# A change to a kernel

A Trainium2 kernel in Tile. Each change is traced through the code before it is run; then its result is given, and at the end why.

## The inputs

The reference program's inputs, by name, type and shape:

~~~text
x: float32 [4, 512, 512]
ctx_1024: float32 [4, 512, 256]
mask_BxS2_bf1: bool [4, 512]
L0_attn_Wq_w: float32 [512, 512]
L0_attn_Wq_b: float32 [512]
L0_attn_Wk_w: float32 [32, 512]
L0_attn_Wk_b: float32 [32]
L0_attn_Wv_w: float32 [32, 512]
L0_attn_Wv_b: float32 [32]
L0_xattn_Wq: float32 [128, 256]
L0_xattn_bq: float32 [128]
L0_xattn_Wk: float32 [128, 256]
L0_xattn_bk: float32 [128]
L0_ffn_gate_up_packed: int32 [2816, 64]
L0_ffn_gate_up_scales: float16 [4, 2816]
L0_ffn_down_packed: int32 [512, 176]
L0_ffn_down_scales: float16 [11, 512]
L1_attn_Wqkv_w: float32 [1536, 512]
L1_attn_Wqkv_b: float32 [1536]
L1_attn_out_w: float32 [512, 512]
L1_attn_out_b: float32 [512]
L1_xattn_Wq: float32 [512, 2048]
L1_xattn_Wk: float32 [256, 1024]
L1_xattn_Wv: float32 [256, 1024]
L1_xattn_Wo: float32 [2048, 512]
L1_ffn_Wr: float32 [32, 512]
L1_ffn_U: float32 [32, 512, 16]
L1_ffn_V: float32 [32, 16, 512]
L1_ffn_attr: float32 [32, 32]
L1_ffn_Wa: float32 [1, 32]
~~~

## The kernel

This version passes the check below. Parts that the changes do not touch are left out, as marked.

~~~python
# ... lines 1 to 3 stand in the diff
import concourse.tile as tile
from concourse import mybir
from concourse.masks import make_identity
from concourse._compat import with_exitstack
F32 = mybir.dt.float32
F32R = mybir.dt.float32r
F16 = mybir.dt.float16
BF16 = mybir.dt.bfloat16
U16 = mybir.dt.uint16
# ... lines 13 to 16 left out
AX = mybir.AxisListType
P = 128
NB = 4
S = 512
D = 512
QT = S // P
KC = D // P
NH = 16
HD = 32
HG = P // HD
CD = 256
CC = CD // P
FI = 1408
NI = FI // P
XH = 128
NS = 32
R = 16
LN_EPS = 1e-5
RMS_EPS = 1e-6
BIG = 1e30
TBUFS = 57
WBUFS = 11
# ... lines 39 to 46 stand in the diff
    nc = tc.nc
    PSUM = bass.MemoryType.PSUM
    base = ctx.enter_context(tc.tile_pool(name="base", bufs=1))
    small = ctx.enter_context(tc.tile_pool(name="small", bufs=4))
# ... lines 51 to 57 stand in the diff
            nc.sync.dma_start(x[:, b * QT + t, :], a["x"][b, t * P : (t + 1) * P, :])
    cols = base.tile([P, 19], F32, name="cols")
    nc.scalar.dma_start(cols, a["cols"])
    mask8 = base.tile([P, NB * QT], U8, name="mask8")
    nc.scalar.dma_start(mask8, a["mask_col"])
    ident = base.tile([P, P], F32, name="ident")
    make_identity(nc, ident)
    identr = base.tile([P, P], F32R, name="identr")
    nc.vector.tensor_copy(identr, ident)
    ones = base.tile([P, HD], F32, name="ones")
    nc.gpsimd.memset(ones, 1.0)
    mhalf = base.tile([P, QT], F32, name="mhalf")
    nc.gpsimd.memset(mhalf, -0.5)
    shift = base.tile([P, 1], I32, name="shift")
    nc.gpsimd.iota(shift, pattern=[[0, 1]], base=0, channel_multiplier=1)
    nc.vector.tensor_scalar(shift, shift, 3, 2, ALU.bitwise_and, ALU.logical_shift_left)
    nc.vector.tensor_scalar(shift, shift, 12, None, ALU.bitwise_xor)
    desc_i = base.tile([P, NS], I32, name="desc_i")
    nc.gpsimd.iota(desc_i, pattern=[[-1, NS]], base=NS, channel_multiplier=0)
    desc = base.tile([P, NS], F32, name="desc")
    nc.vector.tensor_copy(desc, desc_i)
# ... lines 79 to 87 stand in the diff
        return tp_.tile(list(shape), dt, tag="t", name=name)
# ... lines 89 to 95 stand in the diff
                dst, lhsT=l, rhs=r, start=start and i == 0, stop=stop and i == len(pairs) - 1
            )
    def three(dst, pairs, start=True, stop=True):
        got = []
        for (lh, ll), (rh, rl) in pairs:
            got += [(lh, rh), (lh, rl), (ll, rh)]
# ... lines 102 to 141 stand in the diff
    def chunks(w):
        return w.rearrange("(c p) o -> p c o", p=P)
    def layernorm_T(t0, t1, b, before=None):
        st = {"hT": [None] * KC, "h": [None] * QT}
        def stats(t):
            if t == 0:
                st["mv"] = small.tile([P, QT, 2], F32, name="mv")
            s6 = small.tile([P, 6], F32, name="s6")
            nc.vector.bn_stats(s6, x[:, b * QT + t, :])
            nc.vector.bn_aggr(st["mv"][:, t, :], s6)
        def rstd():
            var = small.tile([P, QT], F32, name="var")
            nc.vector.tensor_scalar(var, st["mv"][:, :, 1], LN_EPS, None, ALU.add)
            st["rstd"] = small.tile([P, QT], F32, name="rstd")
            inv_sqrt(st["rstd"], var)
        def norm(t):
            h = st["h"][t] = T(name="h")
            nc.vector.tensor_scalar(
                h,
                x[:, b * QT + t, :],
                st["mv"][:, t, 0:1],
                st["rstd"][:, t : t + 1],
                ALU.subtract,
                ALU.mult,
            )
        def turn(c):
            tp = psum("pj")
            for t in range(QT):
# ... lines 170 to 178 stand in the diff
        cT = []
        def load(c):
# ... lines 181 to 187 stand in the diff
    def project(t0, t1, w, hT, n, done, tag="pj"):
        def whole():
            p = psum(tag)
# ... lines 191 to 207 stand in the diff
            sc = psum("sc")
# ... lines 209 to 229 stand in the diff
            nc.tensor.matmul(
                st,
                lhsT=keys(h)[0 : M0 + 2, tok(k)],
                rhs=u["qs"][h][0 : M0 + 2, :],
                start=True,
# ... lines 235 to 246 stand in the diff
            for h in range(HG):
                nc.tensor.matmul(
                    u["po"][h * HD : (h + 1) * HD, :],
                    lhsT=values(h, k),
                    rhs=u["pT"][k, h],
# ... lines 252 to 348 stand in the diff
            o = slice(j * FI + i * P, j * FI + (i + 1) * P)
            for c in range(KC):
                nc.sync.dma_start(
                    w[:, c * P : (c + 1) * P],
                    a["gu_packed"][c * HD : (c + 1) * HD, o]
                    .unsqueeze(1)
                    .to_broadcast([HD, 4, P]),
                )
            nc.sync.dma_start(
                sc.rearrange("p (c o) -> p c o", c=KC),
                a["gu_scales"][:, o].unsqueeze(0).to_broadcast([P, KC, P]),
            )
        else:
            nc.sync.dma_start(
                w,
# ... lines 364 to 387 stand in the diff
        t0 = now + b * per
        cT = context(t0 - 1.7 * per, b)
        u = {"qk": [None] * 2, "at": [None] * QT, "aT": [None] * QT}
        def both(pq, j, u=u):
            u["qk"][j] = pair(name="qk")
            split(u["qk"][j], pq, cols[:, 5 + j : 6 + j])
        for j in range(2):
            project(
                t0 - (1.35 - 0.15 * j) * per,
                t0 - (1.2 - 0.15 * j) * per,
                lambda k, j=j: wx(slice(k * 2 * P + j * P, k * 2 * P + (j + 1) * P)),
                cT,
                CC,
                lambda pq, j=j, both=both: both(pq, j),
            )
        def energies(t, u=u):
            sc = psum("sc")
            three(sc, [(at(u["qk"][0], ALL, tok(t)), at(u["qk"][1]))])
            nm = small.tile([P, 1], F32, name="nmx")
            nc.vector.tensor_reduce(nm, sc, AX.X, ALU.max, negate=True)
            e = u["at"][t] = T(name="at")
            den = small.tile([P, 1], F32, name="den")
            nc.scalar.activation(e, sc, AF.Exp, bias=nm, accum_out=den)
            rec = small.tile([P, 1], F32, name="rec")
            nc.vector.reciprocal(rec, den)
            nc.vector.tensor_scalar(e, e, rec, None, ALU.mult)
        def turn(k, u=u):
            tp = psum("st")
            for t in range(QT):
                nc.tensor.transpose(tp[:, tok(t)], u["at"][t][:, k * P : (k + 1) * P], ident)
            u["aT"][k] = pair(name="aT")
            split(u["aT"][k], tp)
        put(t0 - 0.9 * per, t0 - 0.5 * per, [lambda t=t, f=energies: f(t) for t in range(QT)])
# ... lines 421 to 427 stand in the diff
    now += NB * per
    per = PER_FF
    for b in range(NB):
        tb = now + b * (NI * per + GAP_FF)
        hT = layernorm_T(tb - 14, tb - 2, b)
        v = {}
        def inner(i, ws, hT=hT):
            st = {}
            def silu(pg):
                st["g"] = T(name="sg")
                nc.scalar.activation(st["g"], pg, AF.Silu, scale=4.0)
            def times(pu):
# ... lines 440 to 453 stand in the diff
            project(
                t0,
                t0 + per / 2,
                lambda k, w=ws[0]: w(slice(k * P, (k + 1) * P)),
                hT,
                KC,
                silu,
                tag="sc",
            )
            project(
                t0 + per / 2,
                t0 + per,
                lambda k, w=ws[1]: w(slice(k * P, (k + 1) * P)),
                hT,
                KC,
                times,
                tag="pj",
# ... lines 471 to 477 stand in the diff
            ss = small.tile([P, QT], F32, name="ss")
            for t in range(QT):
                sq = T(name="sq")
                nc.scalar.activation(sq, y[t], AF.Square, accum_out=ss[:, t : t + 1])
            ms = small.tile([P, QT], F32, name="ms")
            nc.vector.tensor_scalar(ms, ss, 1.0 / D, RMS_EPS / 256, ALU.mult, ALU.add)
            rr = small.tile([P, QT], F32, name="rr")
            inv_sqrt(rr, ms)
# ... lines 486 to 493 stand in the diff
    bias_row = {}
    def load_bias():
        bias_row["t"] = T(name="outb")
# ... lines 497 to 504 stand in the diff
        put(tb + 0.1 * per, tb + 2 * per, [lambda t=t, f=add_bias: f(t) for t in range(QT)])
        wv = [
            weight(
                tb + (0.9 + 0.1 * c) * per,
                ("v1", c),
                a["wqkv1"][c * P : (c + 1) * P, 2 * D : 3 * D],
                keep=True,
            )
            for c in range(KC)
        ]
        v = {}
        def values(k, v=v, hT=hT, wv=wv):
            pv = psum("pj")
            three(pv, [(at(hT[c], ALL, tok(k)), wv[c]()) for c in range(KC)])
            v[k] = T(name="v")
            nc.scalar.copy(v[k], pv)
        put(tb + 1.35 * per, tb + 2.0 * per, [lambda k=k, f=values: f(k) for k in range(QT)])
        oT = []
        for c in range(KC):
            t0 = now + (4 * b + c) * per
            u = {}
# ... lines 526 to 532 stand in the diff
                    keep=True,
                )
# ... lines 535 to 565 stand in the diff
                u,
# ... lines 567 to 572 stand in the diff
            weight(te - 12 + c, ("o1", c), a["wout1"][c * P : (c + 1) * P, :], keep=True)
            for c in range(KC)
        ]
        def project_out(t, b=b, oT=oT, wo=wo):
            po = psum("pj")
            three(po, [(at(oT[c], ALL, tok(t)), wo[c]()) for c in range(KC)])
            add_to_x(b * QT + t, po)
        put(te, te + 0.7 * per, [lambda t=t, f=project_out: f(t) for t in range(QT)])
    now += 16 * per
    per = PER_X1
    now += GAP_X1
    for b in range(NB):
        tb = now + NH * b * per
        cT = context(tb - 3.2 * per, b)
        hT = layernorm_T(tb - 1.9 * per, tb - 1.1 * per, b)
        mk = {}
        def mask_row(b=b, mk=mk):
            m8 = T(U8, name="m8")
            nc.sync.dma_start(m8, a["mask_row"][b : b + 1, :].to_broadcast([P, S]))
            mk["b"] = T(name="mb")
            nc.vector.tensor_scalar(mk["b"], m8, -1.0, BIG, ALU.add, ALU.mult)
        put(tb - 2 * per, tb - 2 * per, [mask_row])
        for g in range(4):
            tg = tb + 4 * g * per
            kv = {"k": [None] * 2, "v": [None] * 2}
            wk = weight(
                tg - 3.2 * per,
                ("xk", g),
                chunks(a["xwk1"][:, 2 * g * XH : 2 * (g + 1) * XH]),
                CC,
                keep=True,
            )
            wv = weight(
                tg - 2.6 * per,
                ("xv", g),
                chunks(a["xwv1"][:, 2 * g * XH : 2 * (g + 1) * XH]),
                CC,
                keep=True,
            )
            def keyed(pk, j, kv=kv):
                kv["k"][j] = pair(name="kT")
                split(kv["k"][j], pk)
            for j in range(2):
                project(
                    tg - (1.9 - 0.3 * j) * per,
                    tg - (1.6 - 0.3 * j) * per,
                    lambda k, j=j, wk=wk: wk(slice(k * 2 * XH + j * XH, k * 2 * XH + (j + 1) * XH)),
                    cT,
                    CC,
                    lambda pk, j=j, f=keyed: f(pk, j),
                )
            def values(k, kv=kv, cT=cT, wv=wv, b=b):
# ... lines 625 to 639 left out
            oT = []
            for i in range(4):
                h = 4 * g + i
                t0 = tg + i * per
                wq = weight(
# ... lines 645 to 648 left out
                    keep=True,
# ... lines 650 to 662 left out
                def score(t, u=u, kv=kv, i=i, mk=mk):
                    sc = psum("sc")
                    three(sc, [(at(u["q"], ALL, tok(t)), at(kv["k"][i // 2]))])
                    pe = u["pe"][t] = T(name="pe")
                    nm = small.tile([P, 1], F32, name="nmc", bufs=6)
# ... lines 668 to 670 left out
                    nms = small.tile([P, 1], F32, name="nmsc", bufs=6)
# ... lines 672 to 677 left out
                def scale(t, u=u):
# ... lines 679 to 682 left out
                def turn(k, u=u):
                    tp = psum("st")
                    for t in range(QT):
                        nc.tensor.transpose(
                            tp[:, tok(t)], u["pe"][t][:, k * P : (k + 1) * P], ident
                        )
                    u["pT"][k] = pair(name="pT")
                    split(u["pT"][k], tp)
                def weigh(k, u=u, kv=kv, i=i, oT=oT):
                    if k == 0:
                        u["po"] = psum("acc")
                    n0 = (i // 2) * XH
                    three(
                        u["po"],
                        [(at(kv["v"][k // 2], ALL, k % 2, slice(n0, n0 + XH)), at(u["pT"][k]))],
# ... lines 698 to 700 left out
                    if k == QT - 1:
                        o = pair(name="o")
                        split(o, u["po"])
                        oT.append(o)
                put(t0, t0 + per, [lambda t=t, f=score: f(t) for t in range(QT)])
                put(
                    t0 + 0.15 * per, t0 + 1.15 * per, [lambda t=t, f=scale: f(t) for t in range(QT)]
                )
                put(t0 + 1.25 * per, t0 + 1.75 * per, [lambda k=k, f=turn: f(k) for k in range(QT)])
                put(t0 + 1.6 * per, t0 + 2.2 * per, [lambda k=k, f=weigh: f(k) for k in range(QT)])
            te = tg + 5.5 * per
            wo = [
                weight(
# ... lines 714 to 716 left out
                    keep=True,
# ... lines 718 to 720 left out
            def project_out(t, b=b, oT=oT, wo=wo):
                po = psum("pj")
                three(po, [(at(oT[i], ALL, tok(t)), wo[i]()) for i in range(4)])
                add_to_x(b * QT + t, po)
            put(te, te + 2 * per, [lambda t=t, f=project_out: f(t) for t in range(QT)])
    now += NB * NH * per
    per = PER_R1
    now += GAP_R1
    r1 = {}
    def prepare():
        at_ = small.tile([P, NS * 32 + 32], F32, name="at_", bufs=1)
        nc.sync.dma_start(at_, a["attr"].to_broadcast([P, NS * 32 + 32]))
        at3 = at_[:, 0 : NS * 32].rearrange("p (s e) -> p s e", s=NS)
        nc.vector.tensor_tensor(
            at3, at3, at_[:, NS * 32 :].unsqueeze(1).to_broadcast([P, NS, 32]), ALU.mult
        )
        az = small.tile([P, NS], F32, name="az", bufs=1)
        nc.vector.tensor_reduce(az, at3, AX.X, ALU.add)
        r1["aw"] = small.tile([P, NS], F32, name="aw", bufs=1)
        nc.scalar.activation(r1["aw"], az, AF.Sigmoid)
        wrs = small.tile([P, KC, NS], F32, name="wrs", bufs=1)
        nc.sync.dma_start(wrs, chunks(a["wr1"]))
# ... lines 743 to 749 stand in the diff
    ]
    wrv = [
        weight(now - 6 + 2 * c, ("rv1", c), a["wrv1"][c * P : (c + 1) * P, :]) for c in range(KC)
    ]
    def wide(t1):
        return t1.unsqueeze(2).to_broadcast([P, QT, NS])
    def along(t1):
        return t1.unsqueeze(1).to_broadcast([P, QT, NS])
    def slots(name):
        return small.tile([P, QT, NS], F32, name=name, bufs=2)
# ... lines 760 to 762 left out
    def reduced(src, op):
        dst = small.tile([P, QT], F32, tag="red", name="red", bufs=8)
        nc.vector.tensor_reduce(dst, src, AX.X, op)
        return dst
    def first_max(src, m, name):
        e = tt(slots(name), src, wide(m), ALU.is_equal)
        tt(e, e, along(desc), ALU.mult)
        return tt(e, e, wide(reduced(e, ALU.max)), ALU.is_equal)
    for b in range(NB):
        t0 = now + b * per
        hT = layernorm_T(t0 - 2.1 * per, t0 - 1.5 * per, b)
        u = {"gu": [None] * QT, "gT": [None] * KC}
        def scores(p, u=u):
            u["scT"] = T(name="scT")
            nc.scalar.copy(u["scT"][0:NS, :], p[0:NS, :])
        def route_part(k, u=u, hT=hT, scores=scores):
            if k == 0:
                u["pst"] = psum("sc")
            three(u["pst"][0:NS, :], [(at(r1["wr"], ALL, k), at(hT[k]))], k == 0, k == KC - 1)
            if k == KC - 1:
                scores(u["pst"])
        put(t0 - 1.45 * per, t0 - 1.2 * per, [lambda k=k, f=route_part: f(k) for k in range(KC)])
        def gates(u=u):
            psc = psum("sc")[:, 0 : QT * NS].rearrange("p (t s) -> p t s", t=QT)
            for t in range(QT):
                nc.tensor.transpose(psc[:, t, :], u["scT"][0:NS, tok(t)], ident[0:NS, 0:NS])
            sc = slots("scn")
            nc.vector.tensor_copy(sc, psc)
            m1 = small.tile([P, QT], F32, name="m1")
            nc.vector.tensor_reduce(m1, sc, AX.X, ALU.max)
            o1 = first_max(sc, m1, "o1")
            rest = slots("rest")
            nc.vector.scalar_tensor_tensor(rest, o1, -3e38, sc, ALU.mult, ALU.add)
            o2 = first_max(rest, reduced(rest, ALU.max), "o2")
            tt(o1, o1, o2, ALU.add)
            e = tt(slots("e"), sc, wide(m1), ALU.subtract)
            nc.scalar.activation(e, e, AF.Exp)
            z = reduced(e, ALU.add)
            nc.vector.reciprocal(z, z)
            tt(e, e, wide(z), ALU.mult)
            tt(e, e, o1, ALU.mult)
            gs = reduced(e, ALU.add)
            nc.vector.tensor_scalar(gs, gs, 1e-8, None, ALU.add)
            nc.vector.reciprocal(gs, gs)
            tt(e, e, wide(gs), ALU.mult)
            gt = small.tile([P, QT], F32, name="gt")
            nc.vector.tensor_reduce(gt, tt(rest, e, along(r1["aw"]), ALU.mult), AX.X, ALU.add)
            nc.vector.tensor_scalar(gt, gt, 0.2, 0.9, ALU.mult, ALU.add)
# ... lines 811 to 817 stand in the diff
                gu.rearrange("p (s r) -> p s r", s=NS),
                pu.rearrange("p (s r) -> p s r", s=NS),
                u["e"][:, t, :].unsqueeze(2).to_broadcast([P, NS, R]),
                ALU.mult,
            )
        def turn(c, u=u):
            tp = psum("st")
            for t in range(QT):
                nc.tensor.transpose(tp[:, tok(t)], u["gu"][t][:, c * P : (c + 1) * P], ident)
            u["gT"][c] = pair(name="gT")
            split(u["gT"][c], tp)
        def outer(t, u=u, b=b):
            po = psum("pj")
            three(po, [(at(u["gT"][c], ALL, tok(t)), wrv[c]()) for c in range(KC)])
            res = T(name="res")
            nc.vector.scalar_tensor_tensor(
                res, po, u["gt"][:, t : t + 1], x[:, b * QT + t, :], ALU.mult, ALU.add
            )
            nc.sync.dma_start(out[b, t * P : (t + 1) * P, :], res)
# ... lines 837 to 843 stand in the diff
    def column(v):
        return np.asarray(v).reshape(-1, P).T
    def halves(v):
        return np.ascontiguousarray(v).view(np.uint16)
    i = {k: np.asarray(v) for k, v in i.items()}
# ... lines 849 to 851 left out
    got = {
        "x": i["x"],
        "ctxT": i["ctx_1024"].reshape(NB * S, CD).T,
        "mask_row": mask,
        "mask_col": mask.reshape(NB * QT, P).T,
        "cols": np.concatenate(
# ... lines 858 to 867 left out
        "wq0": i["L0_attn_Wq_w"].T,
        "wkv0": np.concatenate([kw, kw, kw, i["L0_attn_Wv_w"].T], axis=1),
# ... lines 870 to 885 left out
    return {k: np.ascontiguousarray(v) for k, v in got.items()}
def kernel(**inputs):
    import concourse.bacc as bacc
    from concourse.bass_utils import run_bass_kernel_spmd as run
    arrays = _layout(inputs)
    nc = bacc.Bacc("TRN2", target_bir_lowering=False, num_devices=1)
    args = {
        k: nc.dram_tensor(f"in_{k}", v.shape, mybir.dt.from_np(v.dtype), kind="ExternalInput").ap()
# ... lines 894 to 900 left out
~~~

## The check

Each version is built for the chip and then run in the instruction-level simulator with its race detector on. The run must end, and the outputs must be finite and agree with the reference within bounds. A version can fail by a data race, a semaphore race, a deadlock, NaN or inf, wrong values, a read of memory that it has not written, or a refusal by the build. The simulator fills memory that was never written with NaN and refuses most reads of bytes that still belong to an earlier tile. Tile gives a tile its slot at its first write; tiles of one tag take their slots in the order in which the code first writes them, while other ready work may be reordered; a deadlock over slots is found when the kernel is built.

## Change 1, to the kernel above

~~~diff
--- before.py
+++ after.py
@@ -1,3 +1,4 @@
+import heapq
 import math
 from contextlib import ExitStack
 import concourse.bass as bass
@@ -39,8 +40,16 @@
 START = 45.0
 PER_L0, PER_X0, PER_FF, PER_L1, PER_X1, PER_R1 = 16.5, 19.5, 7.8, 22.5, 13.5, 25.0
 GAP_FF, GAP_L1, GAP_X1, GAP_R1 = 2.0, 14.0, 20.0, 50.0
+A0, A1 = 2.8, 2.2
+BL0, BL1 = (2.0, 1.0), (1.5, 0.6)
+ADD0, ADD1 = 1, 0
+BANKS = {"mm": 5, "sc": 2, "acc": 1}
+Y = "acc", "mm", "mm", "mm"
+TAGS = {"pj": "mm", "st": "mm"}
+LN0, LN1 = 1.5, 1.5
+SUMS = 6.5
 LEAD_FF = 8.0
-DQ0 = 21
+LEAD_DQ = 18.0
 M0 = 96
 @with_exitstack
 def decoder_kernel(ctx: ExitStack, tc: tile.TileContext, a: dict, out: bass.AP):
@@ -51,7 +60,7 @@
     wp = ctx.enter_context(tc.tile_pool(name="weights", bufs=WBUFS))
     tp_ = ctx.enter_context(tc.tile_pool(name="tiles", bufs=TBUFS))
     dram = ctx.enter_context(tc.tile_pool(name="scratch", bufs=1, space=bass.MemoryType.DRAM))
-    ps = ctx.enter_context(tc.tile_pool(name="ps", bufs=2, space=PSUM))
+    ps = ctx.enter_context(tc.tile_pool(name="ps", bufs=1, space=PSUM))
     x = base.tile([P, NB * QT, D], F32, name="x")
     for b in range(NB):
         for t in range(QT):
@@ -79,9 +88,13 @@
     maskf = base.tile([P, NB * QT], F32, name="maskf")
     nc.vector.tensor_copy(maskf, mask8)
     plan = []
+    clock = {"now": 0.0, "n": 0}
     def put(t0, t1, fns):
         for j, fn in enumerate(fns):
-            plan.append((t0 + (t1 - t0) * (j + 0.5) / len(fns), len(plan), fn))
+            clock["n"] += 1
+            heapq.heappush(plan, (t0 + (t1 - t0) * (j + 0.5) / len(fns), clock["n"], fn))
+    def after(dt, fn):
+        put(clock["now"] + dt, clock["now"] + dt, [fn])
     def f32(t):
         return t.bitcast(F32)
     def T(dt=F32, shape=(P, S), name="t"):
@@ -89,7 +102,8 @@
     def pair(shape=(P, S), name="p"):
         return T(F32R, shape, name + "h"), T(F32R, shape, name + "l")
     def psum(tag):
-        return ps.tile([P, S], F32, tag=tag, name=tag)
+        tag = TAGS.get(tag, tag)
+        return ps.tile([P, S], F32, tag=tag, name=tag, bufs=BANKS[tag])
     def mm(dst, pairs, start=True, stop=True):
         for i, (l, r) in enumerate(pairs):
             nc.tensor.matmul(
@@ -102,40 +116,54 @@
         mm(dst, got, start, stop)
     def at(pr, *ix):
         return pr[0][ix], pr[1][ix]
-    def split(pr, src, bias=None):
+    def split(pr, src, bias=None, dt=0.3):
         hi, lo = pr
-        if bias is None:
-            nc.scalar.copy(hi, src)
-            nc.vector.tensor_tensor(lo, src, f32(hi), ALU.subtract)
-        else:
-            nc.scalar.activation(hi, src, AF.Identity, bias=bias)
-            nc.vector.scalar_tensor_tensor(lo, src, bias, f32(hi), ALU.add, ALU.subtract)
-    def split_sbuf(pr, src):
+        def high():
+            if bias is None:
+                nc.scalar.copy(hi, src)
+            else:
+                nc.scalar.activation(hi, src, AF.Identity, bias=bias)
+        def low():
+            if bias is None:
+                nc.vector.tensor_tensor(lo, src, f32(hi), ALU.subtract)
+            else:
+                nc.vector.scalar_tensor_tensor(lo, src, bias, f32(hi), ALU.add, ALU.subtract)
+        after(dt, high)
+        after(dt + 0.7, low)
+    def split_sbuf(pr, src, dt):
         hi, lo = pr
-        nc.vector.tensor_copy(hi, src)
-        nc.gpsimd.tensor_tensor(lo, src, f32(hi), ALU.subtract)
+        after(dt, lambda: nc.vector.tensor_copy(hi, src))
+        after(dt + 0.8, lambda: nc.gpsimd.tensor_tensor(lo, src, f32(hi), ALU.subtract))
     def inv_sqrt(dst, src):
         nc.gpsimd.tensor_tensor(dst, src, mhalf, ALU.pow)
     def add_to_x(t, src):
         nc.vector.tensor_tensor(x[:, t, :], x[:, t, :], src, ALU.add)
     tok = lambda t: slice(t * P, (t + 1) * P)
     ALL = slice(None)
-    stored = {}
+    stored, early = {}, []
+    def split_weight(key, src, cols, keep=True):
+        w = wp.tile([P, 2, S], F32R, tag="w", name="w")
+        st = T(name="ws")
+        nc.sync.dma_start(st if cols is None else st.rearrange("p (c o) -> p c o", c=cols), src)
+        split_sbuf((w[:, 0, :], w[:, 1, :]), st, 3.5)
+        if keep:
+            stored[key] = dram.tile([P, 2, S], F32R, name=f"scr_{len(stored)}")
+            after(8, lambda: nc.sync.dma_start(f32(stored[key]), f32(w)))
+        return w
     def weight(t, key, src, cols=None, keep=False):
         got = {}
         def load():
-            w = wp.tile([P, 2, S], F32R, tag="w", name="w")
-            got["w"] = w
             if key in stored:
-                nc.sync.dma_start(f32(w), f32(stored[key]))
-                return
-            st = T(name="ws")
-            nc.sync.dma_start(st if cols is None else st.rearrange("p (c o) -> p c o", c=cols), src)
-            split_sbuf((w[:, 0, :], w[:, 1, :]), st)
-            if keep:
-                stored[key] = dram.tile([P, 2, S], F32R, name=f"scr_{len(stored)}")
-                nc.sync.dma_start(f32(stored[key]), f32(w))
+                got["w"] = wp.tile([P, 2, S], F32R, tag="w", name="w")
+                nc.sync.dma_start(f32(got["w"]), f32(stored[key]))
+            elif key[0] == "ff":
+                got["w"] = wp.tile([P, 2, S], F32R, tag="w", name="w")
+                dequant(key[1], key[2], got["w"])
+            else:
+                got["w"] = split_weight(key, src, cols, keep)
         put(t, t, [load])
+        if keep:
+            early.append((key, src, cols))
         def parts(sl=ALL):
             return got["w"][:, 0, sl], got["w"][:, 1, sl]
         return parts
@@ -170,9 +198,10 @@
                 nc.tensor.transpose(tp[:, tok(t)], st["h"][t][:, c * P : (c + 1) * P], ident)
             st["hT"][c] = pair(name="hT")
             split(st["hT"][c], tp)
-        m, n = t0 + (t1 - t0) * 0.4, t0 + (t1 - t0) * 0.6
-        put(t0, m, [lambda t=t: stats(t) for t in range(QT)] + [rstd])
-        put(m, n, [lambda t=t: norm(t) for t in range(QT)])
+        m, n = t0 + (t1 - t0) * 0.45, t0 + (t1 - t0) * 0.7
+        put(t0, m, [lambda t=t: stats(t) for t in range(QT)])
+        put(m, m, [rstd])
+        put(m + 0.1, n, [lambda t=t: norm(t) for t in range(QT)])
         put(n, t1, [lambda c=c: turn(c) for c in range(KC)])
         return st["hT"]
     def context(t, b):
@@ -181,7 +210,7 @@
             st = T(name="cst")
             nc.sync.dma_start(st, a["ctxT"][c * P : (c + 1) * P, b * S : (b + 1) * S])
             pr = pair(name="cT")
-            split_sbuf(pr, st)
+            split_sbuf(pr, st, 3.5)
             cT.append(pr)
         put(t, t + 1, [lambda c=c: load(c) for c in range(CC)])
         return cT
@@ -191,17 +220,21 @@
             three(p, [(w(k), at(hT[k])) for k in range(n)])
             done(p)
         put(t0, t1, [whole])
-    def stacks(pr, order):
-        got = []
-        for h in range(HG):
-            st = T(F32R, name="stack")
-            for i, j in enumerate(order):
-                nc.sync.dma_start(
-                    f32(st)[i * HD : (i + 1) * HD, :], f32(pr[j])[h * HD : (h + 1) * HD, :]
-                )
-            got.append(st)
+    def stacks(pr, order, dt):
+        got = [T(F32R, name="stack") for _ in range(HG)]
+        def move(h, i, j):
+            nc.sync.dma_start(
+                f32(got[h])[i * HD : (i + 1) * HD, :], f32(pr[j])[h * HD : (h + 1) * HD, :]
+            )
+        n = 0
+        for part in range(2):
+            for h in range(HG):
+                for i, j in enumerate(order):
+                    if j == part:
+                        after(dt + 1.0 * part + 0.15 * n, lambda a=(h, i, j): move(*a))
+                        n += 1
         return got
-    def group(t0, per, u, keys, values, done):
+    def group(t0, per, u, keys, values, done, on_dve, lead):
         def score(h, t):
             if h == 0 and t == 0:
                 u["nm"] = small.tile([P, QT, HG], F32, name="nm")
@@ -209,21 +242,36 @@
             nc.tensor.matmul(
                 sc, lhsT=u["qs"][h][0:M0, tok(t)], rhs=keys(h)[0:M0, :], start=True, stop=True
             )
-            nc.vector.tensor_reduce(u["nm"][:, t, h : h + 1], sc, AX.X, ALU.max, negate=True)
+            after(
+                0.3,
+                lambda: nc.vector.tensor_reduce(
+                    u["nm"][:, t, h : h + 1], sc, AX.X, ALU.max, negate=True
+                ),
+            )
         def maxima():
             nm = u["nm"]
             nms = small.tile([P, QT, HG, 2], F32R, name="nms")
             nc.vector.tensor_copy(nms[:, :, :, 0], nm)
             nc.vector.tensor_tensor(nms[:, :, :, 1], nm, f32(nms)[:, :, :, 0], ALU.subtract)
-            tp = ps.tile([P, S], F32R, tag="pj", name="pjm")
-            for t in range(QT):
-                nc.tensor.transpose(
-                    tp[0 : 2 * HG, tok(t)], nms[:, t, :, :].rearrange("p h j -> p (h j)"), identr
-                )
-            mT = T(F32R, name="mT")
-            nc.scalar.copy(mT[0 : 2 * HG, :], f32(tp)[0 : 2 * HG, :])
-            for h in range(HG):
-                nc.sync.dma_start(f32(u["qs"][h])[M0 : M0 + 2, :], f32(mT)[2 * h : 2 * h + 2, :])
+            def turn():
+                tag = TAGS.get("pj", "pj")
+                tp = ps.tile([P, S], F32R, tag=tag, name="pjm", bufs=BANKS[tag])
+                for t in range(QT):
+                    nc.tensor.transpose(
+                        tp[0 : 2 * HG, tok(t)],
+                        nms[:, t, :, :].rearrange("p h j -> p (h j)"),
+                        identr,
+                    )
+                mT = T(F32R, name="mT")
+                after(0.3, lambda: nc.scalar.copy(mT[0 : 2 * HG, :], f32(tp)[0 : 2 * HG, :]))
+                for h in range(HG):
+                    after(
+                        0.9,
+                        lambda h=h: nc.sync.dma_start(
+                            f32(u["qs"][h])[M0 : M0 + 2, :], f32(mT)[2 * h : 2 * h + 2, :]
+                        ),
+                    )
+            after(1.2, turn)
         u["pT"], u["acc"] = {}, [None] * HG
         def exps(k, h):
             st = psum("st")
@@ -235,12 +283,17 @@
                 stop=True,
             )
             pT = u["pT"][k, h] = T(name="pT")
-            nc.scalar.activation(pT, st, AF.Exp, scale=1.0 / math.sqrt(HD))
-            if k == 1:
-                u["acc"][h] = T(name="acc")
-                nc.gpsimd.tensor_tensor(u["acc"][h], u["pT"][0, h], pT, ALU.add)
-            elif k > 1:
-                nc.gpsimd.tensor_tensor(u["acc"][h], u["acc"][h], pT, ALU.add)
+            after(
+                0.3, lambda: nc.scalar.activation(pT, st, AF.Exp, scale=1.0 / math.sqrt(HD))
+            )
+            def add():
+                if k == 1:
+                    u["acc"][h] = T(name="acc")
+                first = u["pT"][0, h] if k == 1 else u["acc"][h]
+                eng = nc.vector if k == QT - 1 and h < on_dve else nc.gpsimd
+                eng.tensor_tensor(u["acc"][h], first, pT, ALU.add)
+            if 0 < k < QT - 1 or k and on_dve >= 0:
+                after(1.0, add)
         def weigh(k):
             if k == 0:
                 u["po"] = psum("acc")
@@ -252,97 +305,118 @@
                     start=(k == 0),
                     stop=(k == QT - 1),
                 )
+            if k == QT - 1:
+                u["oT"] = T(name="oT")
+                after(0.9, lambda: nc.scalar.copy(u["oT"], u["po"]))
         def sums():
             pd = psum("pj")
-            for h in range(HG):
-                nc.tensor.matmul(
-                    pd[h * HD : (h + 1) * HD, :], lhsT=ones, rhs=u["acc"][h], start=True, stop=True
-                )
-            done(u["po"], pd)
+            rows = [u["acc"]] + [[u["pT"][QT - 1, h] for h in range(HG)]] * (on_dve < 0)
+            for n, row in enumerate(rows):
+                for h in range(HG):
+                    nc.tensor.matmul(
+                        pd[h * HD : (h + 1) * HD, :],
+                        lhsT=ones,
+                        rhs=row[h],
+                        start=n == 0,
+                        stop=n == len(rows) - 1,
+                    )
+            done(u["oT"], pd)
         put(
-            t0 - 1.3 * per,
-            t0 - 0.35 * per,
+            t0 - lead[0] * per,
+            t0 - lead[1] * per,
             [lambda h=h, t=t: score(h, t) for h in range(HG) for t in range(QT)],
         )
-        put(t0 - 0.34 * per, t0 - 0.34 * per, [maxima])
+        put(t0 - lead[1] * per + 1, t0 - lead[1] * per + 1, [maxima])
         put(t0, t0 + per, [lambda k=k, h=h: exps(k, h) for k in range(QT) for h in range(HG)])
         for k in range(QT):
             e = t0 + per * (4 * k + 5.5) / 16
             put(e, e, [lambda k=k: weigh(k)])
-        e = t0 + per + 6.5
+        e = t0 + per + SUMS
         put(e, e, [sums])
     now = START
     per = PER_L0
-    wq0 = [weight(-9 + c, ("q0", c), a["wq0"][c * P : (c + 1) * P, :]) for c in range(KC)]
-    wkv = weight(-10, "kv0", chunks(a["wkv0"]), KC)
+    wq0 = [weight(-24 + c, ("q0", c), a["wq0"][c * P : (c + 1) * P, :]) for c in range(KC)]
+    wkv = weight(-25, "kv0", chunks(a["wkv0"]), KC)
     for b in range(NB):
-        tb = now + 4 * b * per - 2.4 * per
-        hT = layernorm_T(tb - 0.75 * per, tb - 0.25 * per, b)
+        tb = now + 4 * b * per - (A0 + 0.25) * per
+        hT = layernorm_T(tb - (0.25 + LN0) * per, tb - 0.25 * per, b)
         kv = {}
-        def keys_values(pk, kv=kv):
-            ks = kv["ks"] = T(F32R, name="ks")
-            nc.gpsimd.memset(f32(ks)[M0:P, :], 1.0)
-            nc.scalar.activation(ks[0:M0, :], pk[0:M0, :], AF.Identity, bias=cols[0:M0, 4:5])
-            r = slice(HD, 2 * HD)
-            nc.vector.scalar_tensor_tensor(
-                ks[r, :], pk[r, :], cols[r, 4:5], f32(ks)[r, :], ALU.add, ALU.subtract
-            )
-            kv["vT"] = T(name="vT")
-            nc.scalar.activation(
-                kv["vT"][M0:P, :], pk[M0:P, :], AF.Identity, bias=cols[M0:P, 4:5]
-            )
         def turn_values(kv=kv):
             pv = psum("pj")[:, 0 : QT * HD].rearrange("p (k e) -> p k e", k=QT)
             for k in range(QT):
                 nc.tensor.transpose(pv[:, k, :], kv["vT"][M0:P, tok(k)], ident[M0:P, M0:P])
             kv["v"] = small.tile([P, QT, HD], F32, name="v", bufs=2)
             nc.vector.tensor_copy(kv["v"], pv)
+        def keys_values(pk, kv=kv, turn_values=turn_values):
+            ks = kv["ks"] = T(F32R, name="ks")
+            nc.gpsimd.memset(f32(ks)[M0:P, :], 1.0)
+            nc.scalar.activation(ks[0:M0, :], pk[0:M0, :], AF.Identity, bias=cols[0:M0, 4:5])
+            r = slice(HD, 2 * HD)
+            after(
+                0.8,
+                lambda: nc.vector.scalar_tensor_tensor(
+                    ks[r, :], pk[r, :], cols[r, 4:5], f32(ks)[r, :], ALU.add, ALU.subtract
+                ),
+            )
+            kv["vT"] = T(name="vT")
+            nc.scalar.activation(
+                kv["vT"][M0:P, :], pk[M0:P, :], AF.Identity, bias=cols[M0:P, 4:5]
+            )
+            after(2.5, turn_values)
         project(tb - 0.25 * per, tb, lambda k: wkv(slice(k * P, (k + 1) * P)), hT, KC, keys_values)
-        put(tb + 0.5 * per, tb + 0.5 * per, [turn_values])
         for c in range(KC):
             t0 = now + (4 * b + c) * per
             u = {}
             def queries(pq, u=u, c=c):
                 q = pair(name="q")
-                split(q, pq, cols[:, c : c + 1])
-                u["qs"] = stacks(q, (0, 0, 1))
+                split(q, pq, cols[:, c : c + 1], 2.5)
+                u["qs"] = stacks(q, (0, 0, 1), 3.6)
             project(
-                t0 - 2.4 * per,
-                t0 - 1.9 * per,
+                t0 - (A0 + 0.1) * per,
+                t0 - (A0 - 0.1) * per,
                 lambda k, c=c: wq0[k](slice(c * P, (c + 1) * P)),
                 hT,
                 KC,
                 queries,
             )
-            def turn_back(po, pd, b=b, c=c, u=u, t0=t0):
-                u["oT"], u["dT"] = T(name="oT"), T(name="dT")
-                nc.scalar.copy(u["oT"], po)
-                nc.scalar.copy(u["dT"], pd)
-            def finish(b=b, c=c, u=u):
-                pdn = psum("pj").rearrange("p (t e) -> p t e", t=QT)
-                for t in range(QT):
-                    nc.tensor.transpose(pdn[:, t, :], u["dT"][:, tok(t)], ident)
+            def turn_back(oT, pd, b=b, c=c):
+                dT = T(name="dT")
+                after(1.0, lambda: nc.scalar.copy(dT, pd))
                 rd = small.tile([P, QT, HG], F32, name="rd")
-                nc.vector.reciprocal(rd, pdn.rearrange("p t (h e) -> p t h e", h=HG)[:, :, :, 0])
-                pon = psum("pj").rearrange("p (t e) -> p t e", t=QT)
-                for t in range(QT):
-                    nc.tensor.transpose(pon[:, t, :], u["oT"][:, tok(t)], ident)
-                on = T(shape=(P, QT, P), name="on")
-                for t in range(QT):
-                    nc.vector.tensor_tensor(
-                        on[:, t, :].rearrange("p (h e) -> p h e", h=HG),
-                        pon[:, t, :].rearrange("p (h e) -> p h e", h=HG),
-                        rd[:, t, :].unsqueeze(2).to_broadcast([P, HG, HD]),
-                        ALU.mult,
-                    )
-                xc = x[:, b * QT : (b + 1) * QT, c * P : (c + 1) * P]
-                nc.gpsimd.tensor_tensor(xc, xc, on, ALU.add)
+                def sums_back():
+                    pdn = psum("pj")
+                    for t in range(QT):
+                        nc.tensor.transpose(pdn[:, tok(t)], dT[:, tok(t)], ident)
+                    ds = pdn.rearrange("p (t h e) -> p t h e", t=QT, h=HG)[:, :, :, 0]
+                    after(0.5, lambda: nc.vector.reciprocal(rd, ds))
+                def weighted_back():
+                    pon = psum("pj")
+                    for t in range(QT):
+                        nc.tensor.transpose(pon[:, tok(t)], oT[:, tok(t)], ident)
+                    on = T(name="on")
+                    def over():
+                        nc.vector.tensor_tensor(
+                            on.rearrange("p (g e) -> p g e", e=HD),
+                            pon.rearrange("p (g e) -> p g e", e=HD),
+                            rd.rearrange("p t h -> p (t h)")
+                            .unsqueeze(2)
+                            .to_broadcast([P, QT * HG, HD]),
+                            ALU.mult,
+                        )
+                    def add():
+                        xc = x[:, b * QT : (b + 1) * QT, c * P : (c + 1) * P]
+                        nc.gpsimd.tensor_tensor(
+                            xc, xc, on.rearrange("p (t e) -> p t e", t=QT), ALU.add
+                        )
+                    after(0.8, over)
+                    after(1.8, add)
+                after(2.5, sums_back)
+                after(3.2, weighted_back)
             group(
-                t0, per, u, lambda h, kv=kv: kv["ks"], lambda h, k, kv=kv: kv["v"][:, k, :], turn_back
-            )
-            put(t0 + per + 9, t0 + per + 9, [finish])
-    l0_start, now = now, now + 16 * per
-    def dequant(i, j):
+                t0, per, u, lambda h, kv=kv: kv["ks"], lambda h, k, kv=kv: kv["v"][:, k, :], turn_back, ADD0, BL0
+            )
+    now += 16 * per
+    def dequant(i, j, r):
         w = T(U16, name="dw")
         sc = T(F16, name="dsc")
         if j < 2:
@@ -364,24 +438,28 @@
                 a["dn_packed"][i * HD : (i + 1) * HD, :].unsqueeze(1).to_broadcast([HD, 4, D]),
             )
             nc.sync.dma_start(sc, a["dn_scales"][i : i + 1, :].to_broadcast([P, D]))
-        nc.vector.tensor_scalar(w, w, shift, 0xF000, ALU.logical_shift_left, ALU.bitwise_and)
-        f = T(U16, name="df")
-        nc.vector.tensor_scalar(f, w, 6, 0x3E00, ALU.logical_shift_right, ALU.bitwise_or)
-        g = T(BF16, name="dg")
-        nc.vector.tensor_scalar(g, f.bitcast(BF16), 0.25, -0.25, ALU.min, ALU.add)
-        nc.vector.tensor_tensor(g, f.bitcast(BF16), g, ALU.add)
-        nc.vector.tensor_scalar(w, w, 0x8000, None, ALU.bitwise_and)
-        nc.vector.tensor_tensor(w, w, g.bitcast(U16), ALU.bitwise_or)
-        v = T(name="dv")
-        nc.vector.tensor_tensor(v, w.bitcast(BF16), sc, ALU.mult)
-        r = wp.tile([P, 2, S], F32R, tag="w", name="w")
-        nc.scalar.copy(r[:, 0, :], v)
-        nc.gpsimd.tensor_tensor(r[:, 1, :], v, f32(r)[:, 0, :], ALU.subtract)
+        f, g, v = T(U16, name="df"), T(BF16, name="dg"), T(name="dv")
+        fb = f.bitcast(BF16)
         stored["ff", i, j] = dram.tile([P, 2, S], F32R, name=f"ff_{i}_{j}")
-        nc.sync.dma_start(f32(stored["ff", i, j]), f32(r))
-    todo = [(i, j) for i in range(NI) for j in range(3)]
-    put(l0_start, now - 1.5 * per, [lambda i=i, j=j: dequant(i, j) for i, j in todo[:DQ0]])
-    put(now - 1.5 * per, now + 150, [lambda i=i, j=j: dequant(i, j) for i, j in todo[DQ0:]])
+        dve = nc.vector
+        steps = [
+            lambda: dve.tensor_scalar(
+                w, w, shift, 0xF000, ALU.logical_shift_left, ALU.bitwise_and
+            ),
+            lambda: dve.tensor_scalar(f, w, 6, 0x3E00, ALU.logical_shift_right, ALU.bitwise_or),
+            lambda: dve.tensor_scalar(g, fb, 0.25, -0.25, ALU.min, ALU.add),
+            lambda: dve.tensor_tensor(g, fb, g, ALU.add),
+            lambda: dve.tensor_scalar(w, w, 0x8000, None, ALU.bitwise_and),
+            lambda: dve.tensor_tensor(w, w, g.bitcast(U16), ALU.bitwise_or),
+            lambda: dve.tensor_tensor(v, w.bitcast(BF16), sc, ALU.mult),
+        ]
+        for n, step in enumerate(steps):
+            after(5 + 0.9 * n, step)
+        after(12, lambda: nc.scalar.copy(r[:, 0, :], v))
+        after(
+            13, lambda: nc.gpsimd.tensor_tensor(r[:, 1, :], v, f32(r)[:, 0, :], ALU.subtract)
+        )
+        after(17, lambda: nc.sync.dma_start(f32(stored["ff", i, j]), f32(r)))
     per = PER_X0
     wx = weight(now - 1.9 * per, "x0", chunks(a["wx0"]), CC)
     for b in range(NB):
@@ -421,7 +499,7 @@
         put(t0 - 0.25 * per, t0 + 0.05 * per, [lambda k=k, f=turn: f(k) for k in range(QT)])
         hT = layernorm_T(t0 - 0.6 * per, t0 - 0.1 * per, b)
         def mix(t, u=u, b=b, hT=hT):
-            po = psum("acc")
+            po = psum(("acc", "st")[t % 2])
             three(po, [(at(hT[c], ALL, tok(t)), at(u["aT"][c])) for c in range(KC)])
             add_to_x(b * QT + t, po)
         put(t0 + 0.2 * per, t0 + 0.95 * per, [lambda t=t, f=mix: f(t) for t in range(QT)])
@@ -440,14 +518,18 @@
                 hm = T(name="hm")
                 nc.vector.tensor_tensor(hm, st["g"], pu, ALU.mult)
                 hs = st["hs"] = pair(name="hs")
-                nc.scalar.copy(hs[0], hm)
-                nc.gpsimd.tensor_tensor(hs[1], hm, f32(hs[0]), ALU.subtract)
+                after(1.0, lambda: nc.scalar.copy(hs[0], hm))
+                after(
+                    1.6, lambda: nc.gpsimd.tensor_tensor(hs[1], hm, f32(hs[0]), ALU.subtract)
+                )
             return st, silu, times
         y = {}
         for i in range(NI):
             t0 = tb + i * per
             ws = [
-                weight(t0 + (0, 0.5, 1.6)[j] * per - LEAD_FF, ("ff", i, j), None)
+                weight(
+                    t0 + (0, 0.5, 1.6)[j] * per - (LEAD_FF if b else LEAD_DQ), ("ff", i, j), None
+                )
                 for j in range(3)
             ]
             st, silu, times = inner(i, ws)
@@ -471,7 +553,7 @@
             )
             def outer(t, i=i, st=st, w=ws[2], y=y):
                 if i == 0:
-                    y[t] = psum(("acc", "st")[t % 2])
+                    y[t] = psum(Y[t])
                 three(y[t], [(at(st["hs"], ALL, tok(t)), w())], i == 0, i == NI - 1)
             put(t0 + 1.6 * per, t0 + 2.6 * per, [lambda t=t, f=outer: f(t) for t in range(QT)])
         def finish(b=b, y=y):
@@ -486,8 +568,9 @@
             for t in range(QT):
                 xt = x[:, b * QT + t, :]
                 nc.vector.scalar_tensor_tensor(xt, y[t], rr[:, t : t + 1], xt, ALU.mult, ALU.add)
-        e = tb + NI * per + 1.61 * per
-        put(e, e, [finish])
+        f = tb + NI * per + 1.61 * per
+        put(f, f, [finish])
+    ff_rest = now + NI * per, now + NB * (NI * per + GAP_FF) - 40
     now += NB * (NI * per + GAP_FF)
     per = PER_L1
     now += GAP_L1
@@ -497,8 +580,8 @@
         nc.sync.dma_start(bias_row["t"], a["outb"].to_broadcast([P, D]))
     put(now - 3.2 * per, now - 3.2 * per, [load_bias])
     for b in range(NB):
-        tb = now + 4 * b * per - 2.4 * per
-        hT = layernorm_T(tb - 0.55 * per, tb, b)
+        tb = now + 4 * b * per - (A1 + 0.2) * per
+        hT = layernorm_T(tb - LN1 * per, tb, b)
         def add_bias(t, b=b):
             xt = x[:, b * QT + t, :]
             nc.gpsimd.tensor_tensor(xt, xt, bias_row["t"], ALU.add)
@@ -526,7 +609,7 @@
             for j in range(2):
                 n0 = j * D + c * P
                 w = weight(
-                    t0 - (2.7 - 0.2 * j) * per,
+                    t0 - (A1 + 0.5 - 0.2 * j) * per,
                     ("qk1", j, c),
                     chunks(a["wqkv1"][:, n0 : n0 + P]),
                     KC,
@@ -535,31 +618,33 @@
                 def turned(pq, j=j, c=c, u=u):
                     q = pair(name="q")
                     n = 7 + 4 * j + c
-                    split(q, pq, cols[:, n : n + 1])
+                    split(q, pq, cols[:, n : n + 1], 2.5)
                     if j == 0:
-                        u["qs"] = stacks(q, (0, 0, 1))
+                        u["qs"] = stacks(q, (0, 0, 1), 3.6)
                         return
-                    u["ks"] = stacks(q, (0, 1, 0))
+                    u["ks"] = stacks(q, (0, 1, 0), 3.6)
                     for h in range(HG):
                         nc.gpsimd.memset(f32(u["ks"][h])[M0:P, :], 1.0)
                 project(
-                    t0 - (2.3 - 0.3 * j) * per,
-                    t0 - (2.0 - 0.3 * j) * per,
+                    t0 - (A1 + 0.1 - 0.3 * j) * per,
+                    t0 - (A1 - 0.1 - 0.3 * j) * per,
                     lambda k, w=w: w(slice(k * P, (k + 1) * P)),
                     hT,
                     KC,
                     turned,
                 )
-            def normalise(po, pd, c=c, oT=oT):
+            def normalise(w, pd, c=c, oT=oT):
                 rd = T(name="rdT")
-                nc.vector.reciprocal(rd, pd)
                 on = T(name="on")
-                nc.vector.tensor_tensor(on, po, rd, ALU.mult)
                 o = pair(name="o")
                 bc = cols[:, 15 + c : 16 + c]
-                nc.scalar.activation(o[0], on, AF.Identity, bias=bc)
-                nc.vector.scalar_tensor_tensor(o[1], on, bc, f32(o[0]), ALU.add, ALU.subtract)
                 oT.append(o)
+                for q in range(4):
+                    after(
+                        1.2 + 0.9 * q, lambda q=q: nc.vector.reciprocal(rd[:, tok(q)], pd[:, tok(q)])
+                    )
+                after(5.0, lambda: nc.vector.tensor_tensor(on, w, rd, ALU.mult))
+                split(o, on, bc, 5.8)
             group(
                 t0,
                 per,
@@ -567,6 +652,8 @@
                 lambda h, u=u: u["ks"][h],
                 lambda h, k, v=v, c=c: v[k][:, (4 * c + h) * HD : (4 * c + h + 1) * HD],
                 normalise,
+                ADD1,
+                BL1,
             )
         te = now + 4 * (b + 1) * per + 15
         wo = [
@@ -743,7 +830,7 @@
         wr = r1["wr"] = tuple(
             small.tile([P, KC, NS], F32R, name=f"wr{j}", bufs=1) for j in range(2)
         )
-        split_sbuf(wr, wrs)
+        split_sbuf(wr, wrs, 3.5)
     put(now - 60, now - 60, [prepare])
     wu = [
         weight(now - 16 + 2 * c, ("u1", c), a["wu1"][c * P : (c + 1) * P, :]) for c in range(KC)
@@ -811,7 +898,7 @@
             u["e"], u["gt"] = e, gt
         put(t0 - 1.0 * per, t0 - 1.0 * per, [gates])
         def inner(t, u=u, hT=hT):
-            pu = psum("acc")
+            pu = psum(("acc", "st")[t % 2])
             three(pu, [(at(hT[c], ALL, tok(t)), wu[c]()) for c in range(KC)])
             gu = u["gu"][t] = T(name="gu")
             nc.vector.tensor_tensor(
@@ -837,7 +924,16 @@
         put(t0, t0 + 0.8 * per, [lambda t=t, f=inner: f(t) for t in range(QT)])
         put(t0 + 0.95 * per, t0 + 1.2 * per, [lambda c=c, f=turn: f(c) for c in range(KC)])
         put(t0 + 1.3 * per, t0 + 2.0 * per, [lambda t=t, f=outer: f(t) for t in range(QT)])
-    for _, _, fn in sorted(plan, key=lambda e: e[:2]):
+    first = {}
+    for key, src, c in early:
+        first.setdefault(key, (src, c))
+    put(
+        ff_rest[0],
+        ff_rest[1],
+        [lambda k=k, s=s, c=c: split_weight(k, s, c) for k, (s, c) in first.items()],
+    )
+    while plan:
+        clock["now"], _, fn = heapq.heappop(plan)
         fn()
 def _layout(i):
     import numpy as np
~~~

### Trace

1. Hunks in order.
- Constants: leads, `BANKS` (mm 5, sc 2, acc 1), `TAGS` (pj and st become mm), `Y`.
- The PSUM pool gets `bufs=1`, with a count per tag.
- `plan` becomes a heap; `after` queues a step relative to `clock["now"]`.
- `split`, `split_sbuf`, `stacks`, `group`, `turn_back` and `normalise` defer their evacuations.
- `split_weight` and `early` prebuild the scratch copies.
- `dequant` writes into a given `r`, called from `weight`.
- Layernorm spans change; `mix`, `inner` and `y` use other PSUM tags.
- The end pushes the early weights and drains the heap.

2. PSUM space. Each tile is [128, 512] fp32, or 2 KiB per partition, one bank. 5 + 2 + 1 = 8, and the Trainium skill's PSUM page gives 8 banks. `pjm` is F32R of the same size in tag mm. This fits.

3. Does any consumer get traced before its deferred producer? Layernorm first: `turn` runs at n plus eighths, and the low half comes 1.0 later.
- L0: span 24.75, last turn at t1-0.93, low at t1+0.07; keys project at tb-0.125*16.5 = t1+2.06.
- X0: low at t1+0.63; first mix is 0.39 per later.
- FF: low at tb-1.45; project at tb+1.95.
- L1: low at tb-0.27; project at tb+4.5.
- R1: low at t1+0.44; first `route_part` at t1+2.03.

`rstd` is at m after the last `stats`, and `norm` starts after m+0.1. All of these hold. X1's query projection time is in left-out lines; its hT is ready at tb-14.25.

4. L0 queries at t0-46.2. `split(..., 2.5)` gives high +2.5 and low +3.2. `stacks(..., 3.6)`: part 0 moves n=0..7 at 3.6 to 4.65; part 1 moves n=8..11 at 5.8 to 6.25, reading `pr[1]` written at 3.2. The first score is at about t0-32.5, against t0-40. In L1, j=1 is at t0-1.9*22.5 = t0-42.75, ready by t0-36.5; scores begin at about t0-33.1. Rows 0:96 come from the three moves. Rows 96:98 of qs come from `mT`, those of ks from the memset. Every row is written first.

5. Scores and maxima. L0's last score is at t0-per-0.5, its reduction 0.3 later, `maxima` at t0-per+1. Its `turn` is +1.2, the `mT` copy +0.3 more, the DMAs +0.9 after `turn`: t0-13.4, before `exps` at t0+0.5. L1 ends at t0-0.6*22.5+3.1 = t0-10.4. The order holds.

6. Exps. `pT` is written at +0.3; `add` runs at +1.0. k=1 creates `acc[h]` inside `add`; k=2 and 3 come 4/16 per later each. With ADD0=1 and ADD1=0 the test `0 < k < QT - 1 or k and on_dve >= 0` covers k=1,2,3, so `rows` has one entry and all four pT are counted. `weigh(k)` follows the last head by 2/16 per (2.06 in L0). `sums` at t0+per+6.5 follows the last add at about t0+per+0.5.

7. The single acc bank. `po` starts at 5.5/16 per, ends at 17.5/16, and is copied 0.9 later: t0+18.9 in L0. The next group's first weigh is at t0+16.5*21.5/16 = t0+22.2. X0's first acc mix is at now+5.7, against a copy at now+2.45. FF's `y[0]` ends at `finish`, about end+10.6, before L1's weigh after end+14. X1 evacuates at 2.125 per plus 1.0, and the next head starts at 2.675 per. No cycle appears.

8. FF holds three mm banks through `Y`, leaving two. Can the pj users block? Each pu or layernorm tile is evacuated by work needing no further mm tile. `finish` at 12.61 per follows the last outer at 12.475 per; the next batch's first `y` comes at tb+12.98 per. The release does not depend on a later mm tile.

9. `turn_back`: `oT` is copied at t0+per+2.45, before `sums`. dT +1.0, `sums_back` +2.5, `rd` +3.0, `weighted_back` +3.2, `over` +4.0, `add` +5.0. The view `ds` is [P, 4, 4]; rd flattened and broadcast is [P, 16, 32], matching 512 columns. `over` has one PSUM tensor input; the GpSimd add touches SBUF only, as the skill requires. L1's `normalise`: reciprocals at 1.2 to 3.9, product 5.0, split 5.8 and 6.5; the last o is ready at 13.0 past the group end, and `project_out` starts at 16.97.

10. Dequantisation. For b=0 the load is 18 early, steps at 5 to 10.4, `r` at 12 and 13, so it is whole 5 before the nominal time; gate and up projects come a quarter per later. The DRAM store is +17, and b=1 reads about a batch later. hs in `times` is done at +1.6, against a 6.6 gap. All written in order.

11. Could `key in stored` be true before its DRAM write is traced? `early` starts with v1, then the qk1 keys, in a window from 85.8 into FF to end-40. The first qk1 load is at end-46.75, the first v1 load at end-19.75, while these keys fall at the front of the roughly fifty entries. The last store is at about end-32, well before X1. The store precedes each load.

12. Slot cycles. Weights near end-13: FF about 5, v1 4, qk1 2, about 11 of 11. Their uses need no later weight slot. Tag t in L1 near T0+0.98 per: stacks up to 28, hT 8, h 2, q 2, pT 4, acc 4, v 4, bias 1, and 8 old o tiles, at most about 61 against 57. Does that lock? The 8 o tiles are freed by `project_out`, which needs no t tile, leaving about 53; the k=3 pT tiles counted here are freed by the matmuls of `weigh` and by `add` likewise (of the adds, only the k=1 `add` takes a new t tile, for `acc[h]`). The longer LN1 brings the h tiles into this window, so the margin is thin. The counted tiles give no proven cycle.

13. Remaining. Context splits finish 4.3 after load, against 8.3 in X0. `wr` is ready at now-55.7, first used near now-34. rv1's last chunk is ready at now+4.3, used at now+32. x writes and later-layer reads of each batch keep their order. Closures bind loop values through defaults or local functions.

14. Forecast: no consumer found is traced before its producer, and banks total 8. The riskiest new access is a scratch read through `key in stored`, closed by the early window ending at `- 40` with qk1 and v1 at its front. The remaining risk is tag t occupancy in L1 and the left-out X1 lines. A pass is expected.

Verdict before the run: it passes the check (chance of passing: 77 in 100).

### Result

The version passed the check.

## Why change 1 passed

A near version read memory that it had not written, or went out of bounds:

~~~text
RuntimeError: Attempt to read data for sbuf tensor w_174 (id: 36) accessed memory that's uninitialized
~~~

From that version to this one:

~~~diff
--- before.py
+++ after.py
@@ -336,6 +336,6 @@
     now = START
     per = PER_L0
-    wq0 = [weight(-9 + c, ("q0", c), a["wq0"][c * P : (c + 1) * P, :]) for c in range(KC)]
-    wkv = weight(-10, "kv0", chunks(a["wkv0"]), KC)
+    wq0 = [weight(-24 + c, ("q0", c), a["wq0"][c * P : (c + 1) * P, :]) for c in range(KC)]
+    wkv = weight(-25, "kv0", chunks(a["wkv0"]), KC)
     for b in range(NB):
         tb = now + 4 * b * per - (A0 + 0.25) * per
~~~

The deciding place is the first load of L0's key/value weight. In `split_weight`, `split_sbuf((w[:, 0, :], w[:, 1, :]), st, 3.5)` now defers the write of the weight's high half to load + 3.5 and of its low half to load + 4.3. The plan is traced in time order, so a reader placed earlier gets unwritten bytes; this rule comes from the code and the message.

For b = 0, `tb = now + 4 * b * per - (A0 + 0.25) * per` is 45 - 50.325 = -5.325. The projection runs midway between `tb - 0.25 * per` and `tb`, at -7.39. `wkv = weight(-25, ...)` loads at -25, so its halves are written at -21.5 and -20.7.

The near version loads at -10. Its halves come at -6.5 and -5.7, after the matmuls at -7.39. Its message, "sbuf tensor w_174 ... uninitialized", likely names that `wkv` tile; the message does not give the key. The four `wq0` loads were not the cause even there: the last, at -6, was complete at -1.7, before the first query projection at -1.2. They now finish by -16.7.

The kernel before the change also loaded at -10, but `split_sbuf` wrote both halves inside `load`, and its `tb` was 45 - 39.6 = 5.4.

On a chip. No chip run of this version is shown, and a pass in the simulator leaves that open.

The trace in hindsight. The forecast was right, but the deciding place was never tested: step 1 omits the move of `wkv` and `wq0`, and no step times them. Steps 3, 4 and 10 ask the right question of other tiles.

False numbers: step 10, "against a 6.6 gap": the first `outer` is 7.6 after `times`. Step 11, "at about end-32": the last of the roughly fifty early entries falls half a slot, about 2, before end-40, so its store is near end-34. Step 13, "against 8.3 in X0": the last context load leaves 7.5. Step 13, "first used near now-34": now-35.5. Step 13, "used at now+32": now+34.7.

Step 12's tile counts and the X1 lines left out rested on guesses; the pass settles that neither deadlocks the build or spoils this run.

To carry over. When inline writes become steps deferred in a time-ordered plan and consumers move earlier, compare each producer's load time plus its delays with its first consumer, starting with weights loaded once before the first batch.
